# A change to a kernel

A Trainium2 kernel in raw Bass. Each change is traced through the code before it is run; then its result is given, and at the end why.

## The inputs

From the reference program:

~~~python
kernel_name = 'mk_prb_d1_jaxref_r4_eb16c9'
_drawn_inputs = setup_inputs
def setup_inputs(seed: int=0):
    np.random.seed(seed)
    _w = jnp.asarray
    def _L0_attn_setup():
        import jax, jax.numpy as jnp
        import numpy as np
        D_MODEL = 256
        STATE_DIM = 64
        BATCH = 4
        SEQ_LEN = 1024
        key = jax.random.key(seed)
        k_u, k_B, k_C = jax.random.split(key, 3)
        u = jax.random.normal(k_u, (BATCH, SEQ_LEN, D_MODEL), dtype=jnp.float32)
        log_lambda = jnp.linspace(2.94, 4.6, STATE_DIM, dtype=jnp.float32)
        B_w = jax.random.normal(k_B, (STATE_DIM, D_MODEL), dtype=jnp.float32) / np.sqrt(D_MODEL)
        C_w = jax.random.normal(k_C, (D_MODEL, STATE_DIM), dtype=jnp.float32) / np.sqrt(STATE_DIM)
        D = jnp.ones((D_MODEL,), dtype=jnp.float32)
        return {'u': u, 'log_lambda': log_lambda, 'B_w': B_w, 'C_w': C_w, 'D': D}
    _L0_attn_in = _L0_attn_setup()
    def _L0_ffn_setup():
        import jax, jax.numpy as jnp
        import numpy as np
        B, S, D, E, F = (4, 512, 256, 8, 1024)
        MIN_CAPACITY = 4
        def _make_waff():
            g = D // E
            scale = E / D
            w = np.zeros((E, D), np.float32)
            for i in range(E):
                w[i, i * g:(i + 1) * g] = scale
            return jnp.asarray(w)
        key = jax.random.key(seed)
        ks = jax.random.split(key, 6)
        inputs = jax.random.normal(ks[0], (B, S, D), dtype=jnp.float32)
        W1 = jax.random.normal(ks[1], (E, D, F), dtype=jnp.float32) * (1.0 / np.sqrt(D))
        b1 = jnp.zeros((E, F), dtype=jnp.float32)
        W2 = jax.random.normal(ks[2], (E, F, D), dtype=jnp.float32) * (1.0 / np.sqrt(F))
        b2 = jnp.zeros((E, D), dtype=jnp.float32)
        return {'inputs': inputs, 'waff': _make_waff(), 'W1': W1, 'b1': b1, 'W2': W2, 'b2': b2, 'affinity_threshold': jnp.float32(0.5)}
    _L0_ffn_in = _L0_ffn_setup()
    _d = {'L0_attn_u': _L0_attn_in['u'], 'L0_attn_log_lambda': _L0_attn_in['log_lambda'], 'L0_attn_B_w': _L0_attn_in['B_w'], 'L0_attn_C_w': _L0_attn_in['C_w'], 'L0_attn_D': _L0_attn_in['D'], 'L0_ffn_waff': _L0_ffn_in['waff'], 'L0_ffn_W1': _L0_ffn_in['W1'], 'L0_ffn_b1': _L0_ffn_in['b1'], 'L0_ffn_W2': _L0_ffn_in['W2'], 'L0_ffn_b2': _L0_ffn_in['b2'], 'L0_ffn_affinity_threshold': _L0_ffn_in['affinity_threshold']}
    _x0 = _d['L0_attn_u']
    _d['L0_attn_u'] = jax.random.normal(jax.random.fold_in(jax.random.key(seed), 1), (16, 512, 256), dtype=_x0.dtype)
    del _x0
    return _d
def setup_inputs(seed=0):
    import zlib
    import numpy as np
    out = dict(_drawn_inputs(seed))
    spreads = {'L0_attn_D': (1.0, 0.2), 'L0_ffn_b1': (0.0, 0.302), 'L0_ffn_b2': (0.0, 0.1)}
    factors = {}
    for name, (base, spread) in spreads.items():
        noise = np.random.default_rng([zlib.crc32(name.encode()), seed]).standard_normal(out[name].shape)
        drawn = base * np.exp(spread * noise) if base else spread * noise
        out[name] = jnp.asarray(drawn.astype(out[name].dtype))
    for name, factor in factors.items():
        out[name] = (out[name] * factor).astype(out[name].dtype)
    return out
~~~

## The kernel

This version passes the check below. Parts that the changes do not touch are left out, as marked.

~~~python
import concourse.bass as bass
from concourse import mybir
from contextlib import ExitStack
F32 = mybir.dt.float32
F16 = mybir.dt.float16
I32 = mybir.dt.int32
ACT = mybir.ActivationFunctionType
ALU = mybir.AluOpType
AX = mybir.AxisListType
P = 128
def moe_ssm_kernel(nc, u, log_lambda, B_w, C_w, D_w, waff, W1, b1, W2, b2, threshold, out, xn_dram, base_dram, num_dram):
    B, S, D = u.shape
# ... lines 13 to 17 left out
    TOKENS = B * S
# ... lines 19 to 22 left out
    NS = TOKENS // P + E + PAIRED - 1
    NT = NS // 2
    LEFT = 2 * (NT - MIXED)
# ... lines 26 to 28 left out
    QD = Q * D
    assert N == 64 and B * E == P and K * F == C * D and PAIRS == E and NS % 2 == 0 and NT % 2 == 0 and E - PAIRED <= 2 * MIXED
# ... lines 31 to 40 left out
    base_v = base_dram.rearrange("(b p q) d -> p b (q d)", p=P, q=Q)
    out_rows = out.rearrange("b s d -> (b s) d")
# ... lines 43 to 45 left out
    with ExitStack() as ctx:
        def sb(name, cols, dt=F32, rows=P):
            return ctx.enter_context(nc.sbuf_tensor(name, [rows, cols], dt))
# ... lines 49 to 64 left out
        c_bc = sb("c_bc", D)
# ... lines 66 to 83 left out
        inv_out = sb("inv_out", E)
# ... lines 85 to 89 left out
        idx_x = sb("idx_x", 8, I32)
        idx_b = sb("idx_b", 8, I32)
# ... lines 92 to 117 left out
        g_bc = part(work, 4 * QD, E * D)
# ... lines 119 to 132 left out
        mask_slot = part(work, o, NS)
# ... lines 134 to 136 left out
        tile_expert = part(work, o + 2 * MIXED, NT).bitcast(I32)
        o += 2 * MIXED + NT
# ... lines 139 to 143 left out
        tcmp = part(work, 3 * TE, NT * E)
# ... lines 145 to 147 left out
        junk = g_bc[:, 0:UW // 2].bitcast(F16)
        b1_all = g_bc[:, UW // 2:UW // 2 + E * P]
# ... lines 150 to 153 left out
        def raw_at(n):
            return {14: g_bc, 15: part(area, (UNITS - 1) * UW, UW)}.get(n, raw[n % 4])
# ... lines 156 to 163 left out
        HW = C * W
# ... lines 165 to 168 left out
        yr = [part(ring, 3 * HW + n * 2 * D, 2 * D) for n in range(2)]
        og = [part(ring, 3 * HW + (2 + n) * 2 * D, 2 * D) for n in range(2)]
        bg = [part(work, n * 2 * D, 2 * D) for n in range(2)]
        xg = [part(work, 2 * QD + n * 2 * D, 2 * D) for n in range(2)]
        xhi, xlo = [[part(work, 3 * QD + (2 * m + n) * D, D).bitcast(F16).rearrange("p (k t) -> p k t", k=K)
                     for n in range(2)] for m in range(2)]
        def psum(name, cols):
            return ctx.enter_context(nc.psum_tensor(name, [P, cols], F32))
        ps_t = psum("ps_t", 2 * S)
        ps_bu0 = psum("ps_bu0", S)
        ps_bu1 = psum("ps_bu1", S)
        ps_y = psum("ps_y", QD)
        ps_num = psum("ps_num", TE)
        ps_g = psum("ps_g", TE)
        ps_bu = [ps_bu0, ps_bu1]
        AFF_AT = TE - 1
        ps_h = [ps_t[:, 0:512], ps_t[:, 512:1024], ps_y[:, 0:512], ps_y[:, 512:1024]]
        CQ = C // 4
        QW = CQ * W
        ps_x = [ps_num, ps_g]
        ps_o = ps_bu
        s = {n: sem(n) for n in (
            "p_early", "p_late", "consts", "pe_const", "dve_const", "act_const", "lam_exp",
            "x_in0", "x_in1", "x_in2", "x_in3", "x_in4", "x_in5", "x_in6", "x_in7", "x_in8",
            "w_in0", "w_in1", "w_in2", "w_in3", "w_late0", "w_late1",
            "ve_ok", "std", "rstd_ok", "xn_ok", "xt_ok", "xt_out", "bu_ok", "scan_ok", "num_ok", "y_ok", "dx_ok", "base_ok",
            "xn_out0", "xn_out1", "xn_out2", "xn_out3", "xn_out4", "xn_out5", "xn_out6", "xn_out7",
            "base_out0", "base_out1", "base_out2", "base_out3", "base_out4", "base_out5", "base_out6", "base_out7",
            "wsum_ok", "bound_ok", "wscale_ok", "whi_ok", "wlo_ok", "g_pe", "g_out", "c_ok", "b1_ok",
            "low_ok", "dve_chain", "r_pool", "bmax_ok", "bmax_out", "bmax_in", "bmax_used", "scales_ok",
            "xnorm_ok", "xroot_ok", "gelu_ok", "aff_ok", "affsum_ok", "rows_t", "aff_t", "rows_ok", "oh_ok", "counts_ok", "exp_ok", "counts_used", "tiles_ok", "halves_ok", "sig_ok", "cap_ok", "h_act_ok",
# ... lines 200 to 206 stand in the diff
        w_in = [s[f"w_in{n}"] for n in range(4)]
        base_out = [s[f"base_out{n}"] for n in range(8)]
        xn_out = [s[f"xn_out{n}"] for n in range(8)]
        def wait(eng, sm, v):
            if not (isinstance(v, int) and v <= 0):
                eng.wait_ge(sm, v)
        def every_q(x, q):
            return x.rearrange("n (p q) -> n q p", q=Q)[:, q, :]
        def whole(j):
            return not isinstance(j, int) or j < NT - MIXED
        def experts_of(eng, j):
            if whole(j):
                return [eng.value_load(tile_expert[0:1, bass.ds(j, 1)], min_val=0, max_val=E - 1)]
            return [eng.value_load(half_expert[0:1, 2 * j + h - LEFT:2 * j + h - LEFT + 1], min_val=0, max_val=E - 1)
                    for h in range(2)]
        def group(qt):
            return qt // 2, range(qt % 2 * (C // 2), (qt % 2 + 1) * (C // 2))
        def late_units(j):
            return {4: (EARLY,), 5: (EARLY + 1,), 6: (EARLY + 2, EARLY + 3)}.get(j, ()) if isinstance(j, int) else ()
        def unit(n):
            return n % E, n // E
        SUMS = (1, 2, 3, 4, 6, 7, 8, 9, 10, 11, 12, 14)
        HIGHS = (3, 4, 5, 6, 7, 8, 9, 11, 12, 13, 14, 15)
        def xn_free(eng, i):
            eng.wait_ge(xn_out[i], 16)
            eng.wait_ge(s["dx_ok"], 2 * (2 * i + 2))
            eng.wait_ge(s["xt_ok"], K * (2 * i + 2))
        def home_free(eng, n):
            if n >= EARLY:
                eng.wait_ge(s["kept_inv"], 1)
            if n % 2 == 1:
                eng.wait_ge(base_out[n // 2], 16)
            elif n < EARLY:
                xn_free(eng, n // 2)
        @block.sync
        def _(sp):
            def u_in(i):
                sp.dma_start(xu_cols(i).rearrange("p (b c) -> p b c", b=2), u_v[:, 2 * i:2 * i + 2, :]).then_inc(s[f"x_in{i + 1}"], 16)
            def raw_in(n):
                e, w = unit(n)
                if n == 14:
                    sp.wait_ge(s["wsum_ok"], EARLY)
                    sp.wait_ge(s["wscale_ok"], EARLY)
                elif n == 15:
                    sp.wait_ge(base_out[7], 16)
                elif n >= 4:
                    sp.wait_ge(s["wlo_ok"], n - 3)
# ... lines 254 to 320 left out
        def _(pool):
            g = nc.gpsimd
            link_n = [0]
            def link(ins):
                link_n[0] += 1
                ins.then_inc(s["r_pool"], 1)
                pool.wait_ge(s["r_pool"], link_n[0])
# ... lines 328 to 344 left out
            def gate(before):
                wait(pool, s["gates"], before)
                g.tensor_tensor(cnt[:, 5:6], ones[:, 0:1], ones[:, 0:1], ALU.add).then_inc(s["gates"], 1)
# ... lines 348 to 365 left out
            link(g.tensor_tensor(cap, whole, over, ALU.subtract))
# ... lines 367 to 370 left out
            for p in range(2):
                g.memset(xg[p], 0.0).then_inc(s["cleared"], 1)
            pool.wait_ge(s["low_ok"], 1)
            pool.wait_ge(s["hi_found"], 1)
            g.tensor_scalar(search[:, 4:5], search[:, 0:1], -1.0, None, ALU.mult)
            link(g.tensor_scalar(key_hi, key_hi, search[:, 0:1], 2.0 ** 17, ALU.add, ALU.mult))
            g.memset(search[:, 0:1], -(2.0 ** 15 - 0.5))
            g.tensor_tensor(key_hi, key_hi, low_half, ALU.add).then_inc(s["key_lo_ok"], 1)
            gx, gb, sc = [s["gx0"], s["gx1"]], [s["gb0"], s["gb1"]], [s["sc0"], s["sc1"]]
            pool.wait_ge(s["cleared"], 2)
            pool.wait_ge(s["idx_ok"], 1)
            bound = pool.to_reg(TOKENS - 1)
            def is_tile(j):
                return not isinstance(j, int) or 0 <= j < NT
            def rows_in(m, r, gate_no):
                wait(pool, s["f_xt"], m - 1)
                gate(gate_no)
                direct = isinstance(m, int) and m < 4
                if not direct:
                    g.tensor_copy(idx_x[:, 2 * r:2 * r + 2], idx_all[:, bass.ds(m * 2, 2)]).then_inc(s["ix"], 1)
                    pool.wait_ge(s["ix"], m - 3)
                    gate(gate_no + 1)
                for h in range(2):
                    g.indirect_dma_start(out=xg[r % 2][:, h * D:(h + 1) * D], out_offset=None, in_=xn_dram,
                                         in_offset=bass.IndirectOffsetOnAxis(
                                             ap=idx_all[:, 2 * m + h:2 * m + h + 1] if direct else
                                             idx_x[:, 2 * r + h:2 * r + h + 1], axis=0),
# ... lines 398 to 403 stand in the diff
                    gate_no = gate_no + 1
                if is_tile(t_base):
                    g.tensor_copy(idx_b[:, 2 * rb:2 * rb + 2], idx_all[:, bass.ds(t_base * 2, 2)]).then_inc(s["ib"], 1)
                if is_tile(t_out):
                    for h in range(2):
                        g.indirect_dma_start(out=out_rows,
                                             out_offset=bass.IndirectOffsetOnAxis(
                                                 ap=idx_b[:, 2 * ro + h:2 * ro + h + 1], axis=0),
                                             in_=og[ro % 2][:, h * D:(h + 1) * D], in_offset=None,
                                             bounds_check=bound, oob_is_err=False).then_inc(sc[ro % 2], 16)
                if is_tile(t_base):
                    pool.wait_ge(s["ib"], t_base + 1)
                    gate(gate_no)
                    gate_no = gate_no + 1
                    for h in range(2):
                        g.indirect_dma_start(out=bg[rb % 2][:, h * D:(h + 1) * D], out_offset=None, in_=base_dram,
                                             in_offset=bass.IndirectOffsetOnAxis(
                                                 ap=idx_b[:, 2 * rb + h:2 * rb + h + 1], axis=0),
                                             bounds_check=bound, oob_is_err=False).then_inc(gb[rb % 2], 16)
                return gate_no
            def step(m, r, gate_no):
                if is_tile(m):
                    gate_no = rows_in(m, r, gate_no)
                return out_and_base(m - 7, m - 5, (r + 1) % 4, (r + 3) % 4, gate_no)
            gates = 0
            for m in range(5):
                gates = rows_in(m, m % 4, gates)
            for n in range(8):
                pool.wait_ge(base_out[n], 16)
            for p in range(2):
                g.memset(bg[p], 0.0).then_inc(s["cleared"], 1)
            pool.wait_ge(s["cleared"], 4)
            for m in range(5, 8):
                gates = step(m, m % 4, gates)
            with pool.Fori(2, NT // 4) as i:
                for r in range(4):
                    step(i * 4 + r, r, i * 16 + (gates - 32 + 4 * r))
            gates += 4 * (NT // 4 * 4 - 8)
            for m in range(NT // 4 * 4, NT + 7):
                gates = step(m, m % 4, gates)
            for p in range(2):
                pool.wait_ge(sc[p], 32 * ((NT + 1 - p) // 2))
        @block.scalar
        def _(act):
            a = nc.scalar
            act.dma_start(st_b, B_w).then_inc(s["p_early"], 16)
            act.dma_start(st_w, waff).then_inc(s["p_early"], 16)
            act.dma_start(st_c, C_w.rearrange("(k p) n -> p k n", p=P)).then_inc(s["p_early"], 16)
            act.dma_start(lam[0:N, 0:1], log_lambda).then_inc(s["p_early"], 16)
            act.dma_start(d_bc[:, :], D_w.partition_broadcast(P)).then_inc(s["p_late"], 16)
            act.dma_start(st_b2, b2).then_inc(s["p_late"], 16)
            act.dma_start(st_b1, b1.rearrange("e (c p) -> (e c) p", p=P)).then_inc(s["p_late"], 16)
            act.dma_start(thr_bc[:, :], threshold.partition_broadcast(P)).then_inc(s["p_late"], 16)
            def deviation(i):
                cols = slice(2 * i * Q, (2 * i + 2) * Q)
                act.wait_ge(s["ve_ok"], i + 1)
                a.activation(rstd[:, cols], ve[:, cols], ACT.Sqrt).then_inc(s["std"], 1)
            def normal(b):
                act.wait_ge(s["rstd_ok"], b // 2 + 1)
                for q in range(Q):
                    t = b * Q + q
                    last = a.activation(xn_(b)[:, q * D:(q + 1) * D], xu_(b)[:, q * D:(q + 1) * D], ACT.Identity,
                                        scale=rstd[:, t:t + 1], bias=nmr[:, t:t + 1])
                last.then_inc(s["xn_ok"], 1)
            def turned(b):
                for k in range(K):
                    act.wait_ge(s["xt_ok"], K * b + k + 1)
                    wait(act, s["bu_ok"], b - 1)
# ... lines 472 to 483 left out
            def zero_rows(i):
                act.wait_ge(s["g_pe"], (7, 7, 7, 8)[i])
                act.wait_ge(s["wsum_ok"], EARLY + 2)
                a.copy(g_bc[:, 2 * i * D:(2 * i + 2) * D], zero_out(i)).then_inc(s["g_out"], 1)
# ... lines 488 to 551 left out
            def split_x(j, p):
                act.wait_ge(s["f_xt"], j + 1)
                if not (isinstance(j, int) and j < 2):
                    act.wait_ge(s["f_h"], (j - 1) * 4)
                a.activation(xhi[p].rearrange("p k t -> p (k t)"), ps_x[p][:, 0:K * W], ACT.Copy,
                             scale=XS).then_inc(s["f_xhi"], 1)
            def hidden(j, p, between=None):
                es = experts_of(act, j)
                for qt in range(4):
                    act.wait_ge(s["f_h"], j * 4 + (1 + qt))
                    if not (isinstance(j, int) and j < 1):
                        act.wait_ge(s["f_hlo"], (j - 1) * 4 + (1 + qt))
                    if whole(j):
                        e = es[0]
                        for c in range(qt * CQ, (qt + 1) * CQ):
                            ins = a.activation(h32[:, c * W:(c + 1) * W], ps_h[qt][:, c % CQ * W:(c % CQ + 1) * W], ACT.Gelu,
                                               bias=b1t[:, bass.ds(e * C + c, 1)], scale=inv_in[:, bass.ds(e, 1)])
                    else:
                        h, chunks = group(qt)
                        e = es[h]
                        for i, c in enumerate(chunks):
                            ins = a.activation(h32[:, qt * QW + i * P:qt * QW + (i + 1) * P], ps_h[qt][:, i * P:(i + 1) * P], ACT.Gelu,
                                               bias=b1t[:, bass.ds(e * C + c, 1)], scale=inv_in[:, bass.ds(e, 1)])
                    ins.then_inc(s["f_gelu"], 1)
                    if not isinstance(j, int) or j >= BOTH:
                        act.wait_ge(s["f_y"], j - 1)
                        act.wait_ge(s["f_gelu"], j * 4 + (1 + qt))
                        cs = slice(qt * QW, (qt + 1) * QW)
                        a.activation(hhi[p][:, cs], h32[:, cs], ACT.Copy, scale=h_act[:, bass.ds(e * 4 + qt, 1)]).then_inc(s["f_hhi"], 1)
                    if qt == 1 and between:
                        between()
            def step(j, p):
                if isinstance(j, int) and j == 0:
                    hidden(0, 0, lambda: split_x(1, 1))
                elif isinstance(j, int) and j in (4, 5):
# ... lines 587 to 601 left out
            with act.Fori(PEEL // 2, NT // 2 - 1) as i:
# ... lines 603 to 605 left out
            step(NT - 2, 0)
            hidden(NT - 1, 1)
        @block.tensor
        def _(pe):
# ... lines 610 to 654 left out
            def bound(n, dst):
                return t.matmul(dst, wsum[:, n:n + 1].to_broadcast([P, P]), ident[:], start=True, stop=True)
            pe.wait_ge(s["dve_const"], 1)
            for b in range(B):
# ... lines 659 to 667 left out
                if b - 1 in SUMS:
# ... lines 669 to 672 left out
                    bound(n, ps_g[:, 0:P]).then_inc(s["bound_ok"], 1)
# ... lines 674 to 724 left out
            def late_bounds():
                pe.wait_ge(s["wsum_ok"], UNITS)
                for n in range(EARLY, UNITS):
                    last = bound(n, ps_g[:, (n - EARLY) * P:(n - EARLY + 1) * P])
# ... lines 729 to 735 left out
            gx = [s["gx0"], s["gx1"]]
            def rows_t(j, p, k):
                pe.wait_ge(gx[p], k * 32 + 32)
                if not (isinstance(j, int) and j < 2):
                    pe.wait_ge(s["f_xlo"], j - 1)
                for kk in range(K):
                    for h in range(2):
                        last = t.transpose(ps_x[p][:, kk * W + h * P:kk * W + (h + 1) * P],
                                           xg[p][:, h * D + kk * P:h * D + (kk + 1) * P], ident[:])
                last.then_inc(s["f_xt"], 1)
            def up_weights(j):
                return [pe.snap(e * (2 * UW)) for e in experts_of(pe, j)]
            def up(j, p, w0, between=None):
                pe.wait_ge(s["f_xlo"], j + 1)
                for qt in range(4):
                    if not (isinstance(j, int) and j < 1):
                        pe.wait_ge(s["f_gelu"], (j - 1) * 4 + (1 + qt))
# ... lines 753 to 755 left out
                    for i, c in enumerate(chunks):
                        dst = ps_h[qt][:, i * width:(i + 1) * width]
                        for k in range(K):
                            wh = area16[:, bass.ds(wx + (k * F + c * P), P)]
                            wl = area16[:, bass.ds(wx + (UW + k * F + c * P), P)]
                            t.matmul(dst, wh, xhi[p][:, k, slots], start=(k == 0), stop=False)
                            t.matmul(dst, wh, xlo[p][:, k, slots], start=False, stop=False)
                            last = t.matmul(dst, wl, xhi[p][:, k, slots], start=False, stop=(k == K - 1))
                    last.then_inc(s["f_h"], 1)
                    if qt == 1 and between:
                        between()
            def down(j, p):
                es = experts_of(pe, j)
                w0 = [pe.snap(e * (2 * UW) + HALF16) for e in es]
                if not (isinstance(j, int) and j < 2):
                    pe.wait_ge(s["f_yr"], j - 1)
                if isinstance(j, int) and j < PAIRED:
                    pe.wait_ge(s["wlo_ok"], E + j + 1)
                elif isinstance(j, int) and j < 7:
                    pe.wait_ge(s["wlo_ok"], es[0] + (E + 1))
                if isinstance(j, int) and j < 2:
                    pe.wait_ge(s["g_out"], 3 + j)
                for h in range(2):
                    for c in range(C):
                        if whole(j):
                            if h == 0 and c % CQ == 0:
                                pe.wait_ge(s["f_hlo"], j * 4 + (1 + c // CQ))
                            wx, at = w0[0], c * W + h * P
                        else:
                            if c % (C // 2) == 0:
                                pe.wait_ge(s["f_hlo"], j * 4 + (1 + h * 2 + c // (C // 2)))
                            wx, at = w0[h], h * C * P + c * P
                        wh = area16[:, bass.ds(wx + c * D, D)]
                        wl = area16[:, bass.ds(wx + (UW + c * D), D)]
                        dst = ps_o[p][:, h * D:(h + 1) * D]
                        hh = hhi[p][:, at:at + P]
                        hl = hlo[p][:, at:at + P]
# ... lines 793 to 798 stand in the diff
            pe.wait_ge(s["wlo_ok"], E)
            def step(j, p, k):
                first = j if isinstance(j, int) else PEEL
                if first == 3:
                    pe.wait_ge(s["f_xlo"], 4)
                    late_bounds()
                if first not in (0, 4, 5):
                    rows_t(j + 1, 1 - p, k + p)
                if first == 0:
                    pe.wait_ge(s["rows_ok"], 1)
                    pe.wait_ge(s["base_ok"], B)
                    pe.wait_ge(s["g_out"], 1)
                    def second_rows():
                        pe.wait_ge(s["g_out"], 2)
                        rows_t(1, 1, 0)
                    up(0, 0, first_weights, second_rows)
                else:
                    up(j, p, up_weights(j))
                if first == 4:
                    pe.wait_ge(s["wscale_ok"], EARLY + 1)
                    rows_t(5, 1, 2)
                    kept_rows()
                if first == 5:
                    pe.wait_ge(s["mask_ok"], 1)
                    rows_t(6, 0, 3)
# ... lines 824 to 828 left out
            def mixed(j, p):
                wu = up_weights(j)
                es = experts_of(pe, j - 1)
                wd = [pe.snap(e * (2 * UW) + HALF16) for e in es]
                q = 1 - p
                pe.wait_ge(s["f_xlo"], j + 1)
                pe.wait_ge(s["f_yr"], j - 2)
                for n in range(2 * C):
# ... lines 837 to 839 left out
                    if i == 0:
                        pe.wait_ge(s["f_gelu"], (j - 1) * 4 + (1 + qt))
                    dst = ps_h[qt][:, i * P:(i + 1) * P]
                    for k in range(K):
                        wh = area16[:, bass.ds(wu[h] + (k * F + c * P), P)]
                        wl = area16[:, bass.ds(wu[h] + (UW + k * F + c * P), P)]
                        t.matmul(dst, wh, xhi[p][:, k, slots], start=(k == 0), stop=False)
                        t.matmul(dst, wh, xlo[p][:, k, slots], start=False, stop=False)
                        last = t.matmul(dst, wl, xhi[p][:, k, slots], start=False, stop=(k == K - 1))
                    if i == C // 2 - 1:
                        last.then_inc(s["f_h"], 1)
                    if whole(j - 1):
                        if h == 0 and c % CQ == 0:
                            pe.wait_ge(s["f_hlo"], (j - 1) * 4 + (1 + c // CQ))
                        wx, at = wd[0], c * W + h * P
                    else:
                        if c % (C // 2) == 0:
                            pe.wait_ge(s["f_hlo"], (j - 1) * 4 + (1 + qt))
                        wx, at = wd[h], h * C * P + c * P
                    wh = area16[:, bass.ds(wx + c * D, D)]
                    wl = area16[:, bass.ds(wx + (UW + c * D), D)]
                    out_h = ps_o[q][:, h * D:(h + 1) * D]
# ... lines 862 to 865 left out
                last.then_inc(s["f_y"], 1)
# ... lines 867 to 870 left out
            with pe.Fori(PEEL // 2, NT // 2 - 1) as i:
# ... lines 872 to 874 left out
            rows_t(NT - 1, 1, NT // 2 - 1)
            mixed(NT - 2, 0)
            mixed(NT - 1, 1)
            down(NT - 1, 1)
        @block.vector
        def _(dve):
            v = nc.vector
            link_n = [0]
            def link(ins):
                link_n[0] += 1
                ins.then_inc(s["dve_chain"], 1)
                dve.wait_ge(s["dve_chain"], link_n[0])
            def power_of_two(dst, src, n, exps):
# ... lines 888 to 890 left out
                link(v.tensor_scalar(dst.bitcast(I32), exps, 23, None, ALU.logical_shift_left))
# ... lines 892 to 938 left out
            def low_part(n, src):
# ... lines 940 to 942 left out
                v.scalar_tensor_tensor(out=low(e, w, 0, UW), in0=src, scalar=scale_w[:, n:n + 1], in1=high(e, w, 0, UW),
                                       op0=ALU.mult, op1=ALU.subtract).then_inc(s["wlo_ok"], 1)
# ... lines 945 to 973 left out
            def setup():
                dve.wait_ge(s["pe_const"], 2)
                v.tensor_copy(c_bc[:, :], ps_g[:, 128:128 + D])
# ... lines 977 to 1009 left out
            for b in range(B):
# ... lines 1011 to 1019 left out
                if b == 13:
                    link(v.memset(cnt[:, 0:1], 0.0))
                    v.tensor_scalar(order, iota_f[:, 0:E], -1.0, float(E), ALU.mult, ALU.add)
                    v.tensor_scalar(e_less, iota_f[:, 0:E], float(E), None, ALU.subtract)
# ... lines 1024 to 1050 left out
            link(v.tensor_tensor(te(gap), te(aff), bt_(rowmax), ALU.subtract))
# ... lines 1052 to 1082 left out
            link(v.tensor_tensor(n_e, end9[:, 1:E + 1], end9[:, 0:E], ALU.subtract))
# ... lines 1084 to 1090 left out
            link(v.tensor_tensor(adj, t_incl, tiles_e, ALU.subtract))
            link(v.scalar_tensor_tensor(out=w9[:, 1:E + 1], in0=ps_bu0[:, 0:E], scalar=1.0, in1=so_far, op0=ALU.add, op1=ALU.add))
            link(v.tensor_tensor(n_e, ps_bu0[:, 0:E], w9[:, 0:E], ALU.subtract))
# ... lines 1094 to 1098 left out
            link(v.tensor_tensor(half_at, half_at, odd, ALU.subtract))
            link(v.scalar_tensor_tensor(out=way, in0=half_at, scalar=float(P), in1=ends_e, op0=ALU.mult, op1=ALU.subtract))
# ... lines 1101 to 1143 left out
            iv, none = mask_slot, part(work, 2 * TE, NS)
# ... lines 1145 to 1153 left out
            link(v.tensor_tensor(tc, iota_f[:, 0:NT].rearrange("p (j a) -> p j a", a=1).to_broadcast([P, NT, E]),
                                 t_incl.rearrange("p (a e) -> p a e", a=1).to_broadcast([P, NT, E]), ALU.is_ge))
            te_f = part(work, 2 * TE + NS, NT)
# ... lines 1157 to 1159 left out
            def mixed_halves():
# ... lines 1161 to 1163 left out
                th, eh = [part(work, 3 * TE + NT * E + n * 2 * MIXED * E, 2 * MIXED * E).rearrange("p (j e) -> p j e", e=E) for n in range(2)]
# ... lines 1165 to 1174 left out
            def kept():
# ... lines 1176 to 1186 left out
                link(v.tensor_tensor(small[:, 58:59], cap, cnt[:, 3:4], ALU.subtract))
# ... lines 1188 to 1198 left out
                link(v.tensor_copy(mtok16, both(kept_tok)))
                dve.wait_ge(s["plane_used"], 4)
                for i in range(4):
                    v.tensor_tensor(pairs(planes[i]), pairs(planes[i]), of(mtok16[:, i * TG:(i + 1) * TG, :], NS),
                                    ALU.mult).then_inc(s["slots_ok"], 1)
            def kept_mask():
                dve.wait_ge(s["kept_inv"], 1)
                dve.wait_ge(s["idx_ok"], 1)
                v.tensor_scalar(mask_slot, ps_num[:, 0:NS], 0.5, None, ALU.is_ge).then_inc(s["mask_ok"], 1)
            def tile_scales():
                ex_in = exps[:, 0:E]
                link(v.tensor_scalar(tmp_i[:, 0:E], ex_in, -1.0, 254.0 - 11.0, ALU.mult, ALU.add))
                link(v.tensor_scalar(tmp_i[:, 0:E], tmp_i[:, 0:E], 1.0, None, ALU.max))
                v.tensor_scalar(inv_in[:, :].bitcast(I32), tmp_i[:, 0:E], 23, None, ALU.logical_shift_left).then_inc(s["scales_ok"], 1)
                dve.wait_ge(s["scales_ok"], 1)
                link(v.scalar_tensor_tensor(out=small[:, 48:56], in0=inv_in[:, :], scalar=float(D) * 2.0 ** 15 * XS,
                                            in1=bmax[:, E:2 * E], op0=ALU.mult, op1=ALU.add))
                power_of_two(h_scale[:, :], small[:, 48:56], E, exp_h[:, :])
                v.tensor_copy(h_act[:, :].rearrange("p (e c) -> p e c", c=4),
                              h_scale[:, :].rearrange("p (e a) -> p e a", a=1).to_broadcast([P, E, 4])).then_inc(s["h_act_ok"], 1)
            def out_scales(e0, e1, scaled):
                dve.wait_ge(s["wscale_ok"], scaled)
                t_ = tmp_i[:, e0:e1]
                link(v.scalar_tensor_tensor(out=t_, in0=exps[:, E + e0:E + e1], scalar=-1.0, in1=exp_h[:, e0:e1],
                                            op0=ALU.mult, op1=ALU.subtract))
                link(v.tensor_scalar(t_, t_, 381.0, None, ALU.add))
                link(v.tensor_scalar(t_, t_, 1.0, 254.0, ALU.max, ALU.min))
                link(v.tensor_scalar(inv_out[:, e0:e1].bitcast(I32), t_, 23, None, ALU.logical_shift_left))
            gb = [s["gb0"], s["gb1"]]
            sc = [s["sc0"], s["sc1"]]
            def x_low(j, p):
                dve.wait_ge(s["f_xhi"], j + 1)
                v.scalar_tensor_tensor(out=xlo[p].rearrange("p k t -> p (k t)"), in0=ps_x[p][:, 0:K * W], scalar=XS,
                                       in1=xhi[p].rearrange("p k t -> p (k t)"), op0=ALU.mult,
                                       op1=ALU.subtract).then_inc(s["f_xlo"], 1)
            def h_parts(j, p):
                es = experts_of(dve, j)
                for qt in range(4):
                    e = es[0] if whole(j) else es[group(qt)[0]]
                    cs = slice(qt * QW, (qt + 1) * QW)
                    dve.wait_ge(s["f_gelu"], j * 4 + (1 + qt))
                    if qt == 0 and not (isinstance(j, int) and j < 2):
                        dve.wait_ge(s["f_y"], j - 1)
                    if isinstance(j, int) and j < BOTH:
                        v.tensor_scalar(hhi[p][:, cs], h32[:, cs], h_scale[:, bass.ds(e, 1)], None,
                                        ALU.mult).then_inc(s["f_hfirst"], 1)
                        dve.wait_ge(s["f_hfirst"], j * 4 + (1 + qt))
                    else:
                        dve.wait_ge(s["f_hhi"], (j - BOTH) * 4 + (1 + qt))
                    v.scalar_tensor_tensor(out=hlo[p][:, cs], in0=h32[:, cs], scalar=h_scale[:, bass.ds(e, 1)],
                                           in1=hhi[p][:, cs], op0=ALU.mult, op1=ALU.subtract).then_inc(s["f_hlo"], 1)
            halves = [slice(h * D, (h + 1) * D) for h in range(2)]
            def drained(j, p):
                es = experts_of(dve, j)
                dve.wait_ge(s["f_y"], j + 1)
                if not (isinstance(j, int) and j < 2):
                    dve.wait_ge(s["f_o"], j - 1)
                for h, hs_ in enumerate(halves):
                    e = es[0] if whole(j) else es[h]
                    last = v.scalar_tensor_tensor(out=yr[p][:, hs_], in0=ps_o[p][:, hs_], scalar=inv_out[:, bass.ds(e, 1)],
                                                  in1=g_bc[:, bass.ds(e * D, D)], op0=ALU.mult, op1=ALU.subtract)
                last.then_inc(s["f_yr"], 1)
            def result(j, p, k):
                dve.wait_ge(s["f_yr"], j + 1)
                dve.wait_ge(gb[p], k * 32 + 32)
                for h, hs_ in enumerate(halves):
                    last = v.scalar_tensor_tensor(out=yr[p][:, hs_], in0=yr[p][:, hs_],
                                                  scalar=mask_slot[:, bass.ds(j * 2 + h, 1)], in1=bg[p][:, hs_],
                                                  op0=ALU.mult, op1=ALU.add)
                last.then_inc(s["f_ym"], 1)
                dve.wait_ge(s["f_ym"], j + 1)
                if not (isinstance(k, int) and k == 0):
                    dve.wait_ge(sc[p], k * 32)
                v.tensor_tensor(og[p].rearrange("p (h d) -> p h d", h=2), yr[p].rearrange("p (h d) -> p h d", h=2),
                                c_bc[:, :].rearrange("p (a d) -> p a d", a=1).to_broadcast([P, 2, D]),
                                ALU.add).then_inc(s["f_o"], 1)
            def step(j, p, k):
                x_low(j + 1, 1 - p)
                h_parts(j, p)
                for n in late_units(j):
                    low_part(n, late_at(n))
                result(j - 3, 1 - p, k - 2 + p)
                drained(j - 1, 1 - p)
            def zero_sum():
                dve.wait_ge(s["g_out"], PAIRS // 2)
                t_ = part(work, 2 * TE, 4 * D)
                link(v.tensor_tensor(t_, g_bc[:, 0:4 * D], g_bc[:, 4 * D:8 * D], ALU.add))
                link(v.tensor_tensor(t_[:, 0:2 * D], t_[:, 0:2 * D], t_[:, 2 * D:4 * D], ALU.add))
                link(v.tensor_tensor(t_[:, 0:D], t_[:, 0:D], t_[:, D:2 * D], ALU.add))
                v.tensor_tensor(c_bc[:, :], c_bc[:, :], t_[:, 0:D], ALU.add).then_inc(s["c_ok"], 1)
                dve.wait_ge(s["c_ok"], 1)
            tile_scales()
            largest(14)
            x_low(0, 0)
            largest(13)
            low_part(10, raw[2])
# ... lines 1295 to 1301 left out
            link(v.memset(inv_out[:, E // 2:E], 1.0))
            out_scales(0, E // 2, EARLY)
            drained(0, 0)
# ... lines 1305 to 1307 left out
            drained(1, 1)
            late_scales()
            zero_sum()
            x_low(4, 0)
            kept()
            h_parts(3, 1)
            dve.wait_ge(s["f_yr"], 2)
            out_scales(E // 2, E, EARLY + 1)
            kept_places()
            x_low(5, 1)
            h_parts(4, 0)
            kept_mask()
            dve.wait_ge(s["mask_ok"], 1)
            result(0, 0, 0)
            drained(2, 0)
            low_part(EARLY, late_at(EARLY))
            result(1, 1, 0)
            drained(3, 1)
            for j in range(5, PEEL):
                step(j, j % 2, j // 2)
            mixed_halves()
            with dve.Fori(PEEL // 2, NT // 2 - 1) as i:
                for p in range(2):
                    step(i * 2 + p, p, i)
            dve.wait_ge(s["halves_ok"], 1)
            step(NT - 2, 0, NT // 2 - 1)
            h_parts(NT - 1, 1)
# ... lines 1335 to 1343 stand in the diff
    import numpy as _np
    import concourse.bacc as _bacc
    from concourse.bass_utils import run_bass_kernel_spmd as _run
    nc = _bacc.Bacc("TRN2", target_bir_lowering=False, num_devices=1)
    arrays, args = {}, []
    for name in _INS:
        a = _np.ascontiguousarray(inputs[name])
        if a.ndim == 0:
            a = a.reshape(1)
        arrays[name] = a
        args.append(nc.dram_tensor(name, a.shape, F32, kind="ExternalInput").ap())
    shape = inputs["L0_attn_u"].shape
    out = nc.dram_tensor("out", shape, F32, kind="ExternalOutput").ap()
    rows = [shape[0] * shape[1], shape[2]]
    xn = nc.dram_tensor("xn_rows", rows, F32).ap()
    base = nc.dram_tensor("base_rows", rows, F32).ap()
    num = nc.dram_tensor("router_rows", [shape[0] * inputs["L0_ffn_waff"].shape[0], shape[1]], F32).ap()
    moe_ssm_kernel(nc, *args, out, xn, base, num)
    r = _run(nc, [arrays], core_ids=[0])
    return r.results[0]["out"]
~~~

## The check

Each version is built for the chip and then run in the instruction-level simulator with its race detector on. The run must end, and the outputs must be finite and agree with the reference within bounds. A version can fail by a data race, a semaphore race, a deadlock, NaN or inf, wrong values, a read of memory that it has not written, or a refusal by the build. The simulator fills memory that was never written with NaN and refuses most reads of bytes that still belong to an earlier tile.

## Change 1, to the kernel above

~~~diff
--- before.py
+++ after.py
@@ -200,7 +200,7 @@
             "search", "key_hi_ok", "hi_found", "key_lo_ok", "lo_found", "places_ok", "plane_used", "idx_ok",
             "kept_ok", "kept_t", "kept_read", "slots_ok", "kept_inv", "mask_ok",
             "gx0", "gx1", "gb0", "gb1", "sc0", "sc1", "ix", "ib", "gates", "cleared",
-            "f_xt", "f_xhi", "f_xlo", "f_h", "f_gelu", "f_hhi", "f_hfirst", "f_hlo", "f_y", "f_yr", "f_ym", "f_o")}
+            "f_xt", "f_xhi", "f_xlo", "f_h", "f_gelu", "f_hhi", "f_hfirst", "f_hlo", "f_y", "f_yr", "f_ym", "f_o", "f_half", "f_end")}
         def zero_out(i):
             return [ps_t[:, S:S + 2 * D], ps_g[:, 0:2 * D], ps_bu0[:, 0:2 * D], ps_bu1[:, 0:2 * D]][i]
         block = ctx.enter_context(nc.Block())
@@ -398,6 +398,17 @@
                                          bounds_check=bound, oob_is_err=False).then_inc(gx[r % 2], 16)
                 return gate_no + (1 if direct else 2)
             def out_and_base(t_out, t_base, ro, rb, gate_no):
+                if isinstance(t_out, int) and t_out == NT - 1:
+                    for h in range(2):
+                        pool.wait_ge(s["f_end"], h + 1)
+                        gate(gate_no)
+                        gate_no = gate_no + 1
+                        g.indirect_dma_start(out=out_rows,
+                                             out_offset=bass.IndirectOffsetOnAxis(
+                                                 ap=idx_b[:, 2 * ro + h:2 * ro + h + 1], axis=0),
+                                             in_=og[ro % 2][:, h * D:(h + 1) * D], in_offset=None,
+                                             bounds_check=bound, oob_is_err=False).then_inc(sc[ro % 2], 16)
+                    return gate_no
                 if is_tile(t_out):
                     pool.wait_ge(s["f_o"], t_out + 1)
                     gate(gate_no)
@@ -793,6 +804,8 @@
                         t.matmul(dst, hh, wh, start=(c == 0), stop=False)
                         t.matmul(dst, hh, wl, start=False, stop=False)
                         last = t.matmul(dst, hl, wh, start=False, stop=(c == C - 1))
+                    if h == 0 and isinstance(j, int) and j == NT - 1:
+                        last.then_inc(s["f_half"], 1)
                 last.then_inc(s["f_y"], 1)
             pe.wait_ge(s["idx_ok"], 1)
             pe.wait_ge(s["tiles_ok"], 1)
@@ -1335,9 +1348,21 @@
             result(NT - 4, 0, NT // 2 - 2)
             drained(NT - 2, 0)
             result(NT - 3, 1, NT // 2 - 2)
-            drained(NT - 1, 1)
             result(NT - 2, 0, NT // 2 - 1)
-            result(NT - 1, 1, NT // 2 - 1)
+            es = experts_of(dve, NT - 1)
+            dve.wait_ge(s["f_o"], NT - 2)
+            dve.wait_ge(gb[1], (NT // 2 - 1) * 32 + 32)
+            dve.wait_ge(sc[1], (NT // 2 - 1) * 32)
+            for h, hs_ in enumerate(halves):
+                if h == 0:
+                    dve.wait_ge(s["f_half"], 1)
+                else:
+                    dve.wait_ge(s["f_y"], NT)
+                link(v.scalar_tensor_tensor(out=yr[1][:, hs_], in0=ps_o[1][:, hs_], scalar=inv_out[:, bass.ds(es[h], 1)],
+                                            in1=g_bc[:, bass.ds(es[h] * D, D)], op0=ALU.mult, op1=ALU.subtract))
+                link(v.scalar_tensor_tensor(out=yr[1][:, hs_], in0=yr[1][:, hs_], scalar=mask_slot[:, 2 * NT - 2 + h:2 * NT - 1 + h],
+                                            in1=bg[1][:, hs_], op0=ALU.mult, op1=ALU.add))
+                v.tensor_tensor(og[1][:, hs_], yr[1][:, hs_], c_bc[:, :], ALU.add).then_inc(s["f_end"], 1)
 _INS = ["L0_attn_u", "L0_attn_log_lambda", "L0_attn_B_w", "L0_attn_C_w", "L0_attn_D", "L0_ffn_waff",
         "L0_ffn_W1", "L0_ffn_b1", "L0_ffn_W2", "L0_ffn_b2", "L0_ffn_affinity_threshold"]
 def kernel(**inputs):
~~~

### Trace

1. Hunks in order.
 - Hunk 1 adds semaphores `f_half` and `f_end`.
 - Hunk 2 (Pool) gives tile NT-1 its own branch in `out_and_base`. Each half waits on `f_end`, passes a gate, and is scattered from `og[ro % 2]` with `sc[ro % 2]` +16.
 - Hunk 3 (PE) makes `down(NT-1)` increment `f_half` on the last matmul of h=0, which writes `ps_o[1][:, 0:D]`.
 - Hunk 4 (DVE) drops `drained(NT-1)` and `result(NT-1)`. It adds a per-half chain over `ps_o[1]`, `yr[1]`, `bg[1]` and `og[1]`, with waits on `f_o`, `gb[1]`, `sc[1]`, `f_half` and `f_y`, and increments of `f_end`.

2. Sizes. B=16, S=512, D=256 and P=128, so TOKENS=8192. NT is even by the assert, so NT-1 is odd and its parity is 1. `ps_o = ps_bu`, and `ps_bu1 = psum("ps_bu1", S)` is 512 fp32 columns, or 2048 bytes per partition: exactly one bank. Half 0 is bytes 0 to 1023 and half 1 is bytes 1024 to 2047 of that bank.

3. Pool indices. Is the right slot scattered? Tile NT-1 is reached at m = NT+6, where `m - 7` = NT-1. `ro` = (m+1)%4 = (NT+7)%4 = (NT-1)%4. The index was copied at m = NT+4, where t_base = NT-1 and `rb` = (m+3)%4 = (NT+7)%4. The slots match, and `ro % 2` is 1. The base part skipped by the early return has t_base = NT+1, which is no tile, so nothing is lost.

4. Gate numbers. The new branch uses `gate_no` and `gate_no + 1`. Each `gate` waits for the count before it and adds 1. m = NT+6 is the last iteration of `range(NT // 4 * 4, NT + 7)`, so no later gate number depends on the old total. Inside the Fori, t_out is not an int, so the new branch is not taken there. In `range(5, 8)` it is at most 0. The numbering holds.

5. Scatter counts. Parity 1 gets 32 for each of NT/2 tiles. The final wait at p=1 is `32 * ((NT + 1 - 1) // 2)` = 16·NT, and the new branch still gives two increments of 16. DVE waits for `sc[1]` >= (NT/2-1)·32, which is all of tiles 1 to NT-3. Could a scatter of tile NT-1 help to fill that count? Its first one needs `f_end` 1, which follows this wait on DVE. The wait is met by one set of increments only.

6. Semaphores removed with the old calls. `f_yr` now ends at NT-1, `f_ym` and `f_o` likewise.
 - PE waits for `f_yr` at j-1, at most NT-2.
 - `result(NT-2)` needs `f_yr` NT-1, given by `drained(NT-2)`. It also needs `f_ym` NT-1, its own increment as the (NT-1)th.
 - Pool's ordinary branch ends with tile NT-2 and needs `f_o` NT-1, given by `result(NT-2)`.
 - The wait `f_o` >= NT-2 in the new code is met by `result(NT-3)`.
 No printed wait is left short.

7. Possible cycle. `gb[1]` for tile NT-1 comes from Pool at m = NT+4, behind `f_o` NT-2, which DVE has already passed. `sc[1]` for tile NT-3 is issued in that same step. PE's `down(NT-1, 1)` needs `f_yr` NT-2 and the `f_hlo` counts from `h_parts(NT-1, 1)`, both earlier on DVE. `f_half` therefore arrives, then `f_y` reaches NT. `f_end` goes 1, then 2, and Pool waits for them in that order. There is no cycle.

8. DVE read-after-write. The first operation writes `yr[1][:, hs_]` and is inside `link`, so the second waits for it. The second is also linked before the `tensor_tensor` that writes `og[1]`. The Trainium skill (VectorE page) says the pipeline flush alone does not make such a read safe, but here semaphores do. The h=1 operations use other columns than the unlinked last operation of h=0. Old readers of `yr[1]` are covered by `f_o` NT-2. Old scatter reads of `og[1]` are covered by the `sc[1]` wait. While Pool's DMA reads `og[1][:, 0:D]`, DVE writes only columns D to 2D.

9. Operands. `ps_o[1]` is the only PSUM input of its instruction. The scalar columns `2 * NT - 2 + h` equal j*2+h for j = NT-1. `experts_of(dve, NT-1)` returns two registers, since the tile is not whole for MIXED of at least 1, as the unconditional `es[h]` needs. `halves_ok` was waited on earlier. Legality raises nothing.

10. `f_half` on PE. In `down(NT-1, 1)`, h=0 runs c from 0 to C-1, three matmuls each, into `ps_o[1][:, 0:256]`, and its last matmul gives `f_half` 1. Matmuls complete in order, so half 0 is final by then. The h=1 matmul with `start=(c == 0)` clears written-bits of the bank, not data, so half 0's values survive. Numerically the early read is fine.

11. What does PE do while DVE reads half 0? After `f_half` PE goes straight on to h=1, writing `ps_o[1][:, 256:512]` with 3·C more matmuls on 128 partitions. The only printed wait before them is `f_hlo` at `j * 4 + (1 + h * 2 + c // (C // 2))`. Those counts come from `h_parts(NT-1, 1)`, which DVE issued before the new code. So this wait does not hold PE back until DVE's read has finished. On the DVE side the h=0 read waits for `f_half` 1 only; `f_y` NT is waited on just for h=1. The read `in0=ps_o[1][:, hs_]` and the h=1 writes are therefore unordered in both directions.

12. Do they share a bank? By step 2, yes: same 2 KiB bank, same four quadrants. The Trainium skill's PSUM page states that a TensorE write and a VectorE read on one bank and quadrant at the same time raise a collision, even with disjoint columns, and that guarding must be by bank × quadrant. The old `drained` waited for `f_y` j+1, after both halves, so the whole bank was quiet. The change removes that property for the last tile.

13. Could timing hide it? DVE may arrive late because of `gb[1]` or `result(NT-2)`, but no semaphore enforces that. Usually DVE is waiting for PE here, as the split is meant to overlap the two engines.

14. Weighing. Indexing, gates, counts, chains and liveness all close. One fault remains: DVE's read of half 0 of `ps_bu1` against PE's writes of half 1 in the same bank, ordered by nothing. The bytes are disjoint, so a detector that compared only addresses would let it through; that is the main doubt. The forecast is a PSUM bank conflict reported as a data race.

Verdict before the run: it fails with a data race (chance of passing: 30 in 100).

### Result

The version failed with a data race.

~~~text
PsumBankConflict: PSUM bank conflict (core 0): DVE READ(ps_bu1) and the earlier PE WRITE(ps_bu1) both use PSUM bank 3, partitions 0-31, and nothing orders them: the earlier instruction is PE instruction #4413 and engine DVE is only synchronized with PE instructions through #4389.
Prior Instruction I-10369 :  PE Matmult out=[dt.float32@ps_bu1_set+256:[[512, 128], [1, 256]]] in=[dt.float16@area_set:R[PE_tmp_10359][[65536, 128], [1, 256]], dt.float16@ring_set+12160:[[16384, 128], [1, 128]]] start_tensor_calc=False stop_tensor_calc=True tile_size=(128, 128) tile_position=(0, 0)  update:S[f_y]++1
Current Instruction I-12236 : DVE TensorScalarPtr out=[dt.float32@ring_set+6656:[[8192, 128], [1, 256]]] in=[dt.float32@ps_bu1_set:[[512, 128], [1, 256]], dt.float32@inv_out_set:R[DVE_tmp_12239][[8, 128], [1, 1]], dt.float32@work_set:R[DVE_tmp_12247][[10240, 128], [1, 256]]] op0=AluOpType.mult reverse0=False op1=AluOpType.subtract reverse1=False apply_transpose=False is_tensor_scalar_addr=False is_scalar_tensor_tensor=True is_tensor_tensor_scan=False negate_second_output=False  update:S[dve_chain]++1
~~~

## Trying a fix

Steps 11 and 12 found this. Half 1's last matmul writes `ps_bu1+256` with `f_y`, PE #4413, and DVE's half 0 read of `ps_bu1` in bank 3 is synchronized only through PE #4389. The halves need separate banks; `ps_x[0]` is idle by then.

~~~diff
--- before.py
+++ after.py
@@ -799,5 +799,6 @@
                         wh = area16[:, bass.ds(wx + c * D, D)]
                         wl = area16[:, bass.ds(wx + (UW + c * D), D)]
-                        dst = ps_o[p][:, h * D:(h + 1) * D]
+                        split = h == 1 and isinstance(j, int) and j == NT - 1
+                        dst = (ps_x[0] if split else ps_o[p])[:, h * D:(h + 1) * D]
                         hh = hhi[p][:, at:at + P]
                         hl = hlo[p][:, at:at + P]
@@ -1359,5 +1360,5 @@
                 else:
                     dve.wait_ge(s["f_y"], NT)
-                link(v.scalar_tensor_tensor(out=yr[1][:, hs_], in0=ps_o[1][:, hs_], scalar=inv_out[:, bass.ds(es[h], 1)],
+                link(v.scalar_tensor_tensor(out=yr[1][:, hs_], in0=(ps_o[1], ps_x[0])[h][:, hs_], scalar=inv_out[:, bass.ds(es[h], 1)],
                                             in1=g_bc[:, bass.ds(es[h] * D, D)], op0=ALU.mult, op1=ALU.subtract))
                 link(v.scalar_tensor_tensor(out=yr[1][:, hs_], in0=yr[1][:, hs_], scalar=mask_slot[:, 2 * NT - 2 + h:2 * NT - 1 + h],
~~~

Half 1 now goes to `ps_num`, so PE and DVE can overlap in different banks. Its last x rows, tile NT-2, were read by ACT and then DVE before `f_xlo` NT-1, and `mixed(NT - 1, 1)` has already waited for `f_xlo` NT. No wait or count changes; `start=True` overwrites old data. The remaining risk is a left-out use of `ps_num` near the end, or a fault the bank conflict hid in the scatters. Chance of passing: 87 in 100.

The patched version passed the check.

The run confirms that moving half 1 of the last tile to `ps_num` clears the conflict; the patched version was not run on a chip. It cures the fault: DVE can still drain half 0 while PE works on half 1, with no wait added and no part of the change given up. "The halves need separate banks" holds only if that overlap is kept; a PE wait for DVE's half 0 read would also order them. No other printed place drains a half early.

## Why change 1 failed

By the Trainium skill's PSUM page, accesses by two engines must be ordered per bank and quadrant, even at disjoint columns. Before the change, `drained(NT - 1, 1)` waited for `f_y` at NT, after both halves, so no matmul was left to write the bank. By that page a chip overlapping these accesses raises a collision and mostly reads wrong data.

The trace in hindsight. The forecast was right, and by the real cause. Steps 11 and 12 decided it, and both hold: the first gives the missing order and the second the shared bank. The slots in step 3, the gate order in step 4, the scatter total in step 5 and the semaphore ends in step 6 also hold, and the patched version passed with all of them unchanged.

The result settles the doubt in step 14: the checker compares banks, not only addresses. Step 13's "Usually DVE is waiting for PE here" is a guess about timing. Step 9's MIXED of at least 1 rests on a left-out value, though building the version evaluates `es[1]`, which a whole tile would not have.

To carry over. When a change lets VectorE or ScalarE drain part of a PSUM tile before the whole accumulation is signalled, check which bank and quadrants the matmuls issued after that early signal write. Disjoint columns of one 2 KiB bank in the same quadrant still need a wait, or one of the accesses must move to another bank or quadrant.
